# A change to a kernel

A Trainium2 kernel in raw Bass. Each change is traced through the code before it is run; then its result is given, and at the end why.

## The inputs

From the reference program:

~~~python
kernel_name = 'mk_flamingo_gated_d1_seqx_r2_9fb81b'
~~~

The reference program's inputs, by name, type and shape:

~~~text
x: float32 [4, 1024, 1024]
ctx_512: float32 [4, 1024, 256]
mask_SxS2_bk1: bool [1024, 1024]
mask_BxS2_bf0: bool [4, 1024]
g_xattn: float32 [1]
g_ffn: float32 [1]
L0_xattn_Wq: float32 [256, 256]
L0_xattn_bq: float32 [256]
L0_xattn_Wk: float32 [256, 256]
L0_xattn_bk: float32 [256]
L0_ffn_gate_w: float32 [64, 1024]
L0_ffn_wg: float32 [64, 1024, 384]
L0_ffn_wu: float32 [64, 1024, 384]
L0_ffn_wd: float32 [64, 384, 1024]
~~~

## The kernel

This version passes the check below. Parts that the changes do not touch are left out, as marked.

~~~python
from contextlib import ExitStack
import numpy as np
import concourse.bass as bass
from concourse import mybir
P = 128
ALU = mybir.AluOpType
ACT = mybir.ActivationFunctionType
F32 = mybir.dt.float32
BF16 = mybir.dt.bfloat16
I32 = mybir.dt.int32
U32 = mybir.dt.uint32
U8 = mybir.dt.uint8
MASKED = -1.0e30
LN_EPS = 1.0e-5
CAP = 256
TOPK = 8
class Chain:
    def __init__(self, eng, sem):
        self.eng, self.sem, self.base, self.n = eng, sem, 0, 0
    def mark(self, ins):
        ins.then_inc(self.sem, 1)
        self.n += 1
        return self.base + self.n
    def wait(self, value):
        self.eng.wait_ge(self.sem, value)
    def link(self, ins):
        self.wait(self.mark(ins))
    def enter(self, passes_before, per_pass):
        self.start = self.base + self.n
        self.base, self.n = self.start + passes_before * per_pass, 0
    def leave(self, passes, per_pass):
        assert self.n == per_pass, (self.n, per_pass)
        self.base, self.n = self.start + passes * per_pass, 0
def flamingo_moe(nc, x, ctxT, mask, kpm, g_x, g_f, wqT, bqT, wkT, bkT, gwT, wg, wu, wd, out):
    B, CP, CC, S = ctxT.shape
    T, H = x.shape
    E, _, KH, I = wg.shape
    MI = I // P
    TB = S // P
    NH = 512
    D = CC * P
    HW = H + E
    N = B * TB
    BIG = 65536.0
    KEY0 = BIG * E
    ROWS = T + CAP
    assert CP == P and KH * P == H == S and CAP == 2 * P and MI * P == I
    h_rows = nc.dram_tensor("h_rows", [ROWS, HW], F32, kind="Internal").ap()
    place_table = nc.dram_tensor("place_table", [CAP * E, 1], I32, kind="Internal").ap()
    with ExitStack() as ctx:
        def sem(name):
            return ctx.enter_context(nc.semaphore(name))
        def sb(name, shape, dt, where=ctx):
            return where.enter_context(nc.sbuf_tensor(name, shape, dt))
        raw_g = [sb(f"raw_g{u}", [P, KH, I], F32) for u in range(2)]
        raw_u = [sb(f"raw_u{u}", [P, KH, I], F32) for u in range(2)]
        raw_d = sb("raw_d", [P, MI, H], F32)
        ident = sb("ident", [P, P], F32)
        table = sb("table", [P, 2, E], I32)
        token_no = sb("token_no", [P, N], I32)
        where8 = [sb(f"where8_{i}", [P, TOPK], I32) for i in range(2)]
        a_mem = ExitStack()
        before = sb("before", [P, P], BF16, a_mem)
# ... lines 64 to 78 left out
        xb = [sb(f"xb{i}", [P, H], F32, a_mem) for i in range(4)]
        junk = sb("junk", [P, S], BF16, a_mem)
        zb = [sb(f"zb{i}", [P, S], F32, a_mem) for i in range(2)]
        hT = sb("hT", [P, KH, P], F32, a_mem)
        hrow = [sb(f"hrow{i}", [P, HW], F32, a_mem) for i in range(4)]
        xsum = sb("xsum", [P, 4], F32, a_mem)
        nmean = sb("nmean", [P, 4], F32, a_mem)
        xssq = sb("xssq", [P, 4], F32, a_mem)
# ... lines 87 to 89 left out
        nbias = [sb(f"nbias{i}", [P, 1], F32, a_mem) for i in range(2)]
# ... lines 91 to 100 left out
        ew = [sb(f"ew{i}", [P, E], F32, a_mem) for i in range(2)]
        q_ = sb("q_", [P, E], F32, a_mem)
        fits = sb("fits", [P, E], F32, a_mem)
# ... lines 104 to 106 left out
        r8 = sb("r8", [P, 2], F32, a_mem)
        a_mem.close()
        split_g = [sb(f"split_g{u}", [P, 2, KH, I], BF16) for u in range(2)]
        split_u = [sb(f"split_u{u}", [P, 2, KH, I], BF16) for u in range(2)]
        split_d = sb("split_d", [P, 2, MI, H], BF16)
        xg = [sb(f"xg{u}", [P, 2, HW], F32) for u in range(2)]
        xT = [sb(f"xT{u}", [P, KH, 2, CAP], BF16) for u in range(2)]
        g_idx = [sb(f"g_idx{u}", [P, 2], I32) for u in range(2)]
        s_idx = [sb(f"s_idx{u}", [P, 2], I32) for u in range(2)]
        wcol = [sb(f"wcol{u}", [P, 2], F32) for u in range(2)]
        sil = sb("sil", [P, MI, CAP], F32)
        prod = sb("prod", [P, MI, CAP], F32)
        act = [sb(f"act{u}", [P, 2, MI, CAP], BF16) for u in range(2)]
        ob = [sb(f"ob{u}", [P, 2, H], F32) for u in range(2)]
        consts_made = sem("consts_made")
# ... lines 122 to 124 left out
        rows_cleared = sem("rows_cleared")
# ... lines 126 to 150 left out
        routed = sem("routed")
        x1_stored = [sem(f"x1_stored{i}") for i in range(4)]
        h_stored = [sem(f"h_stored{i}") for i in range(4)]
        places_stored = [sem(f"places_stored{i}") for i in range(2)]
        table_loaded = sem("table_loaded")
# ... lines 156 to 163 left out
        d_high, d_low = sem("d_high"), sem("d_low")
        gathered = [sem(f"gathered{u}") for u in range(2)]
        wcol_ready = sem("wcol_ready")
        xT_done = sem("xT_done")
        xT_high = sem("xT_high")
        xT_out = sem("xT_out")
        gu_done = sem("gu_done")
        sil_done = sem("sil_done")
        act_ready = sem("act_ready")
        down_done = sem("down_done")
        down_out = sem("down_out")
        scattered = sem("scattered")
        CONSTS = 8
        SMALL = 3
        p_mem = ExitStack()
        ps = lambda name, shape, dt, where: where.enter_context(nc.psum_tensor(name, shape, dt))
        ps_s = ps("ps_s", [P, S], F32, p_mem)
        ps_t = ps("ps_t", [P, KH, P], F32, p_mem)
        ps_j = ps("ps_j", [P, NH], F32, p_mem)
        ps_l = ps("ps_l", [P, E], F32, p_mem)
        ps_p = ps("ps_p", [P, E], F32, p_mem)
        p_mem.close()
        ps_gu = [ps(f"ps_gu{m}", [P, 2, CAP], F32, ctx) for m in range(MI)]
        ps_x = [ps(f"ps_x{i}", [P, 2, CAP], F32, ctx) for i in range(2)]
        ps_d = [ps(f"ps_d{i}", [P, NH], F32, ctx) for i in range(3)]
        block = ctx.enter_context(nc.Block())
        CHUNKS = [(1, 0, 0), (1, 0, 1), (1, 1, 0), (1, 1, 1), (0, 0, 0), (0, 1, 0), (0, 0, 1), (0, 1, 1)]
        def attention_done(eng):
            eng.wait_ge(routed, N)
            for i in range(4):
                eng.wait_ge(x1_stored[i], 16 * N // 4)
                eng.wait_ge(h_stored[i], 16 * N // 4)
        @block.sync
        def _(sp):
            def load_ctx(b):
                sp.dma_start(ctx_sb[b % 2][:], ctxT[b]).then_inc(ctx_loaded[b % 2], 16)
            def load_kpm(b):
                sp.dma_start(kpm_u8[:], kpm[b].partition_broadcast(P)).then_inc(kpm_loaded, 16)
            def load_x(g):
                sp.dma_start(xb[g % 4][:], x[g * P:(g + 1) * P, :]).then_inc(x_loaded[g % 4], 16)
            def load_expert(e, u):
                sp.dma_start(raw_g[u][:], wg[bass.ds(e, 1)].rearrange("e p k i -> p (e k) i")).then_inc(g_loaded[u], 16)
                sp.dma_start(raw_u[u][:], wu[bass.ds(e, 1)].rearrange("e p k i -> p (e k) i")).then_inc(u_loaded[u], 16)
            def load_down(e):
                sp.dma_start(raw_d[:], wd[bass.ds(e, 1)].rearrange("e p m h -> p (e m) h")).then_inc(d_loaded, 16)
            def store_h(g):
                sp.wait_ge(routed, g + 1)
                sp.dma_start(h_rows[g * P:(g + 1) * P, :], hrow[g % 4][:]).then_inc(h_stored[g % 4], 16)
            sp.dma_start(w_qk[:, 1], wkT).then_inc(w_loaded, 16)
            sp.dma_start(b_qk[:, 1], bkT).then_inc(w_loaded, 16)
            load_ctx(0)
# ... lines 215 to 226 left out
            sp.wait_ge(consts_made, CONSTS)
            for half in range(2):
                r = slice(T + half * P, T + (half + 1) * P)
                sp.dma_start(h_rows[r, :], hrow[3][:]).then_inc(rows_cleared, 16)
                sp.dma_start(out[r, :], hrow[3][:, 0:H]).then_inc(rows_cleared, 16)
            sp.dma_start(place_table.rearrange("(p k) o -> p (k o)", p=P),
                         free_rows[:].rearrange("p t e -> p (t e)")).then_inc(rows_cleared, 16)
            for g in range(N):
                b, j = g // TB, g % TB
                sp.wait_ge(x1_ready, g + 1)
                sp.dma_start(out[g * P:(g + 1) * P, :], xb[g % 4][:]).then_inc(x1_stored[g % 4], 16)
                if g >= 2:
                    store_h(g - 2)
# ... lines 240 to 257 left out
                store_h(g)
            for i in range(2):
                sp.wait_ge(places_stored[i], 16 * TOPK * N // 2)
            sp.dma_start(table[:].rearrange("p t e -> p (t e)"),
                         place_table.rearrange("(p k) o -> p (k o)", p=P)).then_inc(table_loaded, 16)
            def expert(e, u, ahead):
                if ahead >= 1:
                    sp.wait_ge(d_low, 2 * e + 2)
                    load_down(e + 1)
                if ahead >= 2:
                    sp.wait_ge(g_low, 2 * e + 2)
                    sp.wait_ge(u_low, 2 * e + 2)
                    load_expert(e + 2, u)
# ... lines 271 to 276 left out
        def _(pe):
            def project(b, i):
                which, o, n = CHUNKS[i]
                bank = ps_t[:, 0:NH // P].rearrange("p k t -> p (k t)") if b == 0 and i % 2 else ps_j[:]
                pe.wait_ge(ctx_loaded[b % 2], 16 * (b // 2 + 1))
                behind = 8 * b + i - (1 if b == 0 else 0)
                if behind > 0:
                    pe.wait_ge(proj_out, behind)
                for k in range(CC):
                    mm = pe.matmul(bank, w_qk[:, which, k, o * P:(o + 1) * P], ctx_sb[b % 2][:, k, n * NH:(n + 1) * NH],
                                   start=(k == 0), stop=(k == CC - 1))
                mm.then_inc(proj_done, 1)
            def scores(g):
                b, j = g // TB, g % TB
                pe.wait_ge(proj_out, 8 * b + (6 if j < TB // 2 else 8))
                if g:
                    pe.wait_ge(scores_used, g)
                for n in range(S // NH):
                    for k in range(CC):
                        mm = pe.matmul(ps_s[:, n * NH:(n + 1) * NH], qk[b % 2][:, 0, k, j * P:(j + 1) * P],
                                       qk[b % 2][:, 1, k, n * NH:(n + 1) * NH], start=(k == 0), stop=(k == CC - 1))
                mm.then_inc(scores_done, 1)
            def turn_h(g):
                pe.wait_ge(h_done, g + 1)
                if g:
                    pe.wait_ge(hT_out, g)
                for k in range(KH):
                    mm = pe.transpose(ps_t[:, k, :], hrow[g % 4][:, k * P:(k + 1) * P], ident[:])
                mm.then_inc(hT_done, 1)
            def logits(g):
                pe.wait_ge(hT_out, g + 1)
                if g:
                    pe.wait_ge(chosen, g)
                for k in range(KH):
                    mm = pe.matmul(ps_l[:], hT[:, k, :], gw_sb[:, k, :], start=(k == 0), stop=(k == KH - 1))
                mm.then_inc(logits_done, 1)
            def positions(g):
                pe.wait_ge(chosen, g + 1)
                if g:
                    pe.wait_ge(routed, g)
                pe.matmul(ps_p[:], before[:], sel[g % 2][:], start=True, stop=False)
                pe.matmul(ps_p[:], ones[:], taken[g % 2][:], start=False, stop=True).then_inc(pos_done, 1)
            pe.wait_ge(w_loaded, 16 * 4)
            for i in range(6):
# ... lines 321 to 335 left out
                    turn_h(g)
                if g + TB < N:
                    project(g // TB + 1, g % TB)
            def turn(e, u, q, first=False):
                pe.wait_ge(gathered[u], 16 * (e - u) + 32)
                if not (first and q < 2):
                    pe.wait_ge(xT_out, 4 * e + q - 1)
                for kk in range(2):
                    for half in range(2):
                        at = (2 * q + kk) * P
                        mm = pe.transpose(ps_x[q % 2][:, kk, half * P:(half + 1) * P], xg[u][:, half, at:at + P], ident[:])
                mm.then_inc(xT_done, 1)
            PAIRS = ((0, 0), (0, 1), (1, 0))
            def gate_up(e, u, m, first=False):
                if not first:
                    pe.wait_ge(act_ready, MI * e - MI + m + 1)
                for t, w in ((0, split_g[u]), (1, split_u[u])):
                    if m == 0:
                        pe.wait_ge((g_low, u_low)[t], 2 * e + 2)
                    for k in range(KH):
                        if m == 0 and t == 0 and k % 2 == 0:
                            pe.wait_ge(xT_out, 4 * e + k // 2 + 1)
                        for wi, xi in PAIRS:
                            mm = pe.matmul(ps_gu[m][:, t, :], w[:, wi, k, m * P:(m + 1) * P], xT[u][:, k, xi, :],
                                           start=(k == 0 and (wi, xi) == (0, 0)),
                                           stop=(k == KH - 1 and (wi, xi) == (1, 0)))
                mm.then_inc(gu_done, 1)
            def down_part(u, n, ms):
                half, c = n // 2, n % 2
                for m in ms:
                    for wi, ai in PAIRS:
                        mm = pe.matmul(ps_d[n % 3][:], act[u][:, ai, m, half * P:(half + 1) * P],
                                       split_d[:, wi, m, c * NH:(c + 1) * NH],
                                       start=(m == 0 and (wi, ai) == (0, 0)),
                                       stop=(m == MI - 1 and (wi, ai) == (1, 0)))
                return mm
            def down(e, u, first=False):
                pe.wait_ge(d_low, 2 * e + 2)
                pe.wait_ge(act_ready, MI * e + MI - 1)
                for n in range(2):
                    if not first:
                        pe.wait_ge(down_out, 4 * e - 2 * n)
                    down_part(u, n, range(MI - 1))
                pe.wait_ge(act_ready, MI * e + MI)
                for n in range(2):
                    down_part(u, n, [MI - 1]).then_inc(down_done, 1)
                if not first:
                    pe.wait_ge(down_out, 4 * e - 1)
                down_part(u, 2, range(MI)).then_inc(down_done, 1)
                pe.wait_ge(down_out, 4 * e + 1)
                down_part(u, 3, range(MI)).then_inc(down_done, 1)
            def expert(e, u, first=False, last=False):
                for m in range(MI):
                    gate_up(e, u, m, first)
                    if m < 2 and not last:
                        turn(e + 1, 1 - u, 2 * m)
                        turn(e + 1, 1 - u, 2 * m + 1)
                down(e, u, first)
            attention_done(pe)
            for q in range(4):
                turn(0, 0, q, True)
            expert(0, 0, True)
            with pe.Fori(0, E // 2 - 1) as i:
                expert(2 * i + 1, 1)
                expert(2 * i + 2, 0)
            expert(E - 1, 1, False, True)
        @block.scalar
        def _(s):
            chain = Chain(s, act_chain)
            s.wait_ge(w_loaded, 16 * 4)
            def project_out(b, i):
                which, o, n = CHUNKS[i]
                bank = ps_t[:, 0:NH // P].rearrange("p k t -> p (k t)") if b == 0 and i % 2 else ps_j[:]
                s.wait_ge(proj_done, 8 * b + i + 1)
                if b >= 2 and i == 0:
                    s.wait_ge(scores_done, (b - 1) * TB)
                s.activation(qk[b % 2][:, which, o, n * NH:(n + 1) * NH], bank, ACT.Identity,
                             bias=b_qk[:, which, o:o + 1]).then_inc(proj_out, 1)
            def x_sum(g):
                s.wait_ge(x_loaded[g % 4], 16 * (g // 4 + 1))
                if g == 1:
                    s.wait_ge(x_summed, 1)
                if g >= 2:
                    s.wait_ge(x_squared, g)
                s.activation(junk[:], xb[g % 4][:], ACT.Identity, accum_out=xsum[:, g % 4:g % 4 + 1]).then_inc(x_summed, 1)
            def x_square(g):
                s.wait_ge(nmean_ready, g + 1)
                s.wait_ge(x_summed, max(g + 1, 2))
                s.activation(junk[:], xb[g % 4][:], ACT.Square, bias=nmean[:, g % 4:g % 4 + 1],
                             accum_out=xssq[:, g % 4:g % 4 + 1]).then_inc(x_squared, 1)
            def softmax(g):
                s.wait_ge(z_ready, g + 1)
                s.activation(zb[g % 2][:], zb[g % 2][:], ACT.Exp, bias=sc[g % 2][:, 2:3], scale=norm[1 - g % 2][:, 1:2],
                             accum_out=psum_p[:, g % 2:g % 2 + 1]).then_inc(exp_done, 1)
            def normalize(g):
                s.wait_ge(norm_ready, g + 2)
                if g >= 2:
                    s.wait_ge(h_done, g - 1)
                chain.link(s.activation(nbias[g % 2][:], sc[g % 2][:, 9:10], ACT.Copy, scale=norm[g % 2][:, 0:1]))
                if g == 3:
                    s.wait_ge(rows_cleared, 16 * 5)
                if g >= 4:
                    s.wait_ge(h_stored[g % 4], 16 * (g // 4))
                s.activation(hrow[g % 4][:, 0:H], xb[g % 4][:], ACT.Identity, bias=nbias[g % 2][:],
                             scale=norm[g % 2][:, 0:1]).then_inc(h_done, 1)
            def turned_out(g):
                s.wait_ge(hT_done, g + 1)
                if g:
                    s.wait_ge(logits_done, g)
                s.activation(hT[:], ps_t[:], ACT.Copy).then_inc(hT_out, 1)
            def expert_weights(g):
                u = g % 2
                s.wait_ge(chosen, g + 1)
                if g:
                    s.wait_ge(ew_done, g)
                s.activation(e8[:], top[u][:], ACT.Exp, bias=ntop[u][:], accum_out=e8sum[u][:])
                s.activation(ew[u][:], lg[u][:], ACT.Exp, bias=ntop[u][:]).then_inc(ew_done, 1)
            for i in range(6):
                project_out(0, i)
# ... lines 455 to 477 left out
            attention_done(s)
            def gate_high(e, u, part, first=False):
                s.wait_ge(g_loaded[u], 8 * (e - u) + 16)
                if not first:
                    s.wait_ge(gu_done, MI * e - MI)
                ks = slice(part * KH // 2, (part + 1) * KH // 2)
                s.activation(split_g[u][:, 0, ks], raw_g[u][:, ks], ACT.Copy).then_inc(g_high, 1)
            def up_high(e, u, part, first=False):
                s.wait_ge(u_loaded[u], 8 * (e - u) + 16)
                if not first:
                    s.wait_ge(gu_done, MI * e - MI)
                ks = slice(part * KH // 2, (part + 1) * KH // 2)
                s.activation(split_u[u][:, 0, ks], raw_u[u][:, ks], ACT.Copy).then_inc(u_high, 1)
            def down_high(e, part, first=False):
                s.wait_ge(d_loaded, 16 * e + 16)
                if not first:
                    s.wait_ge(down_done, 4 * e)
                cs = slice(part * NH, (part + 1) * NH)
                s.activation(split_d[:, 0, :, cs], raw_d[:, :, cs], ACT.Copy).then_inc(d_high, 1)
            def silu(e, m):
                s.wait_ge(gu_done, MI * e + m + 1)
                s.activation(sil[:, m], ps_gu[m][:, 0], ACT.Silu).then_inc(sil_done, 1)
            def turned_high(e, u, q):
                s.wait_ge(xT_done, 4 * e + q + 1)
                s.activation(xT[u][:, 2 * q:2 * q + 2, 0], ps_x[q % 2][:], ACT.Copy).then_inc(xT_high, 1)
            def rows_out(e, u, first=False):
                s.wait_ge(wcol_ready, e + 1)
                if not first:
                    s.wait_ge(scattered, 32 * e - 32)
                for n in range(4):
                    s.wait_ge(down_done, 4 * e + n + 1)
                    s.activation(ob[u][:, n // 2, n % 2 * NH:(n % 2 + 1) * NH], ps_d[n % 3][:], ACT.Copy,
                                 scale=wcol[u][:, n // 2:n // 2 + 1]).then_inc(down_out, 1)
            def expert(e, u, first=False, last=False):
                none_before = first and u == 0
                down_high(e, 0, none_before)
                down_high(e, 1, none_before)
                silu(e, 0)
                if not last:
                    turned_high(e + 1, 1 - u, 0)
                    turned_high(e + 1, 1 - u, 1)
                    gate_high(e + 1, 1 - u, 0, none_before)
                    gate_high(e + 1, 1 - u, 1, none_before)
                silu(e, 1)
                if not last:
                    turned_high(e + 1, 1 - u, 2)
                    turned_high(e + 1, 1 - u, 3)
                    up_high(e + 1, 1 - u, 0, none_before)
                silu(e, 2)
                if not last:
                    up_high(e + 1, 1 - u, 1, none_before)
                rows_out(e, u, first)
# ... lines 530 to 543 left out
        def _(v):
            chain = Chain(v, dve_chain)
            def minus_mean(g):
                v.wait_ge(x_summed, g + 1)
                v.tensor_scalar(nmean[:, g % 4:g % 4 + 1], xsum[:, g % 4:g % 4 + 1], -1.0 / H, None,
                                ALU.mult).then_inc(nmean_ready, 1)
            def x_variance(g):
                v.wait_ge(x_squared, g + 1)
                return v.tensor_scalar(sc[1 - g % 2][:, 7:8], xssq[:, g % 4:g % 4 + 1], D / H, D * LN_EPS, ALU.mult, ALU.add)
            def scaled_scores(g):
                v.wait_ge(nmean_ready, g + 1)
                v.wait_ge(scores_done, g + 1)
                v.scalar_tensor_tensor(zb[g % 2][:], xb[g % 4][:], nmean[:, g % 4:g % 4 + 1], ps_s[:], ALU.add,
                                       ALU.mult).then_inc(scores_used, 1)
            def key_mask(b):
                v.wait_ge(kpm_loaded, 16 * (b + 1))
                v.tensor_scalar(kpm_add[:], kpm_u8[:], MASKED, None, ALU.mult).then_inc(kpm_used, 1)
            def both(g):
                v.wait_ge(kpm_used, g // TB + 1)
                return chain.mark(v.tensor_tensor(both_add[:, g % 2], mask_add[:, g % TB], kpm_add[:], ALU.add))
            def route(g):
# ... lines 565 to 583 left out
                    v.wait_ge(places_stored[u], 16 * TOPK * (g // 2))
                chain.wait(r)
                chain.mark(v.tensor_scalar(where8[u][:], key8[:], -1.0, KEY0, ALU.mult, ALU.add))
                v.scalar_tensor_tensor(hrow[g % 4][:, H:HW], ew[u][:], r8[:, 1:2], fits[:], ALU.mult,
                                       ALU.mult).then_inc(routed, 1)
                yield
            def choose(g):
                u = g % 2
                v.wait_ge(logits_done, g + 1)
                if g >= 2:
                    v.wait_ge(ew_done, g - 1)
                t = chain.mark(v.tensor_copy(lg[u][:], ps_l[:]))
                yield
                chain.wait(t)
                t = chain.mark(v.max(top[u][:], lg[u][:]))
                yield
                chain.wait(t)
                t = chain.mark(v.match_replace(left[:], top[u][:], lg[u][:], -3.0e38))
                v.tensor_scalar(ntop[u][:], top[u][:, 0:1], -1.0, None, ALU.mult)
                yield
                chain.wait(t)
                if g >= 1:
                    v.wait_ge(pos_done, g)
                t = chain.mark(v.tensor_scalar(sel[u][:], left[:], -3.0e38, None, ALU.is_le))
                yield
                chain.wait(t)
                v.tensor_tensor(taken[1 - u][:], taken[u][:], sel[u][:], ALU.add).then_inc(chosen, 1)
                yield
            v.wait_ge(mask_loaded, 16)
            for j in range(TB):
                v.tensor_scalar(mask_add[:, j], mask_u8[:, j], MASKED, None, ALU.mult).then_inc(mask_used, 1)
            chain.mark(v.memset(taken[0][:], 0.0))
            key_mask(0)
# ... lines 617 to 624 left out
            for g in range(N):
# ... lines 626 to 646 left out
                v.wait_ge(x_squared, g + 1)
                v.scalar_tensor_tensor(xb[f][:], zb[u][:], c[:, 5:6], xb[f][:], ALU.mult, ALU.add).then_inc(x1_ready, 1)
                next(places, None)
                v.wait_ge(x1_ready, g + 1)
# ... lines 651 to 662 left out
                if g + 1 < N:
                    x_variance(g + 1)
                v.tensor_scalar(c[:, 6:7], c[:, 11:12], LN_EPS, None, ALU.add).then_inc(var_ready, 1)
                for _ in older:
                    pass
# ... lines 668 to 676 left out
            attention_done(v)
            def gate_low(e, u, part):
                v.wait_ge(g_high, 2 * e + part + 1)
                ks = slice(part * KH // 2, (part + 1) * KH // 2)
                v.tensor_tensor(split_g[u][:, 1, ks], raw_g[u][:, ks], split_g[u][:, 0, ks], ALU.subtract).then_inc(g_low, 1)
            def up_low(e, u, part):
                v.wait_ge(u_high, 2 * e + part + 1)
                ks = slice(part * KH // 2, (part + 1) * KH // 2)
                v.tensor_tensor(split_u[u][:, 1, ks], raw_u[u][:, ks], split_u[u][:, 0, ks], ALU.subtract).then_inc(u_low, 1)
            def down_low(e, part):
                v.wait_ge(d_high, 2 * e + part + 1)
                cs = slice(part * NH, (part + 1) * NH)
                v.tensor_tensor(split_d[:, 1, :, cs], raw_d[:, :, cs], split_d[:, 0, :, cs], ALU.subtract
                                ).then_inc(d_low, 1)
            def activate(e, u, m, first):
                v.wait_ge(sil_done, MI * e + m + 1)
                if m == 0 and not first:
                    v.wait_ge(down_done, 4 * e - 4)
                chain.link(v.tensor_tensor(prod[:, m], sil[:, m], ps_gu[m][:, 1], ALU.mult))
                chain.link(v.tensor_copy(act[u][:, 0, m], prod[:, m]))
                v.tensor_tensor(act[u][:, 1, m], prod[:, m], act[u][:, 0, m], ALU.subtract).then_inc(act_ready, 1)
            def turned_low(e, u, q):
                v.wait_ge(xT_high, 4 * e + q + 1)
                v.tensor_tensor(xT[u][:, 2 * q:2 * q + 2, 1], ps_x[q % 2][:], xT[u][:, 2 * q:2 * q + 2, 0], ALU.subtract
                                ).then_inc(xT_out, 1)
            def expert(e, u, first=False, last=False):
                down_low(e, 0)
                down_low(e, 1)
                activate(e, u, 0, first)
                if not last:
                    turned_low(e + 1, 1 - u, 0)
                    turned_low(e + 1, 1 - u, 1)
                    gate_low(e + 1, 1 - u, 0)
                    gate_low(e + 1, 1 - u, 1)
                activate(e, u, 1, first)
                if not last:
                    turned_low(e + 1, 1 - u, 2)
                    turned_low(e + 1, 1 - u, 3)
                    up_low(e + 1, 1 - u, 0)
                activate(e, u, 2, first)
                if not last:
                    up_low(e + 1, 1 - u, 1)
            for part in range(2):
                gate_low(0, 0, part)
            for part in range(2):
                up_low(0, 0, part)
            for q in range(4):
                turned_low(0, 0, q)
            expert(0, 0, True)
            expert(1, 1, True)
# ... lines 727 to 734 left out
        def _(p):
# ... lines 736 to 739 left out
            made = chain.mark(p.memset(before[:], 1.0))
            p.memset(hrow[3][:], 0.0).then_inc(consts_made, 1)
            p.iota(free_rows[:], pattern=[[1, 2], [0, E]], base=T, channel_multiplier=2).then_inc(consts_made, 1)
            p.iota(token_no[:], pattern=[[P, N]], base=0, channel_multiplier=1).then_inc(consts_made, 1)
            p.iota(expert_no[:], pattern=[[1, E]], base=0, channel_multiplier=0,
                   allow_small_or_imprecise_dtypes=True).then_inc(consts_made, 1)
            chain.wait(made)
            p.affine_select(out=ident[:], in_=ident[:], compare_op=ALU.not_equal, fill=1.0, base=0,
                            pattern=[[-1, P]], channel_multiplier=1).then_inc(consts_made, 1)
            p.affine_select(out=before[:], in_=before[:], compare_op=ALU.is_gt, fill=0.0, base=0,
                            pattern=[[1, P]], channel_multiplier=-1).then_inc(consts_made, 1)
            def x1_norm(g):
                u = g % 2
                p.wait_ge(var_ready, g + 2)
                if g >= 2:
                    p.wait_ge(h_done, g - 1)
                n = 2 if g + 1 < N else 1
                p.tensor_tensor(norm[u][:, 0:n], sc[u][:, 6:6 + n], half_pow[:, 0:n], ALU.pow).then_inc(norm_ready, 1)
            def scatter_places(g):
                u = g % 2
                p.wait_ge(routed, g + 1)
                for k in range(TOPK):
                    p.indirect_dma_start(
                        out=place_table, out_offset=bass.IndirectOffsetOnAxis(ap=where8[u][:, k:k + 1].bitcast(U32), axis=0),
                        in_=token_no[:, g:g + 1], in_offset=None, bounds_check=CAP * E - 1, oob_is_err=False,
                    ).then_inc(places_stored[u], 16)
            p.wait_ge(consts_made, CONSTS)
            p.wait_ge(var_ready, 1)
            p.tensor_tensor(norm[1][:, 1:2], sc[1][:, 7:8], half_pow[:, 0:1], ALU.pow).then_inc(norm_ready, 1)
            p.wait_ge(rows_cleared, 16 * 5)
            for g in range(N + 2):
                if g < N:
# ... lines 772 to 774 left out
            attention_done(p)
            for i in range(2):
                p.wait_ge(places_stored[i], 16 * TOPK * N // 2)
            p.wait_ge(table_loaded, 16)
            last_row = p.alloc_register("last_row")
            p.reg_mov(last_row, ROWS - 1)
            def hold():
                p.reg_alu(last_row, last_row, ROWS - 1, op=ALU.min)
            def gather(e, u):
                chain.link(p.tensor_copy(g_idx[u][:], table[:, :, bass.ds(e, 1)].rearrange("p t e -> p (t e)")))
                hold()
                for half in range(2):
                    p.indirect_dma_start(
                        out=xg[u][:, half, :], out_offset=None, in_=h_rows,
                        in_offset=bass.IndirectOffsetOnAxis(ap=g_idx[u][:, half:half + 1].bitcast(U32), axis=0),
                        bounds_check=last_row, oob_is_err=True,
                    ).then_inc(gathered[u], 16)
            def weights(e, u, first=False):
                p.wait_ge(gathered[u], 16 * (e - u) + 32)
                if not first:
                    p.wait_ge(down_out, 4 * e - 4)
                    p.wait_ge(scattered, 32 * e - 32)
                p.tensor_copy(wcol[u][:], xg[u][:, :, bass.ds(e + H, 1)].rearrange("p t e -> p (t e)")
                              ).then_inc(wcol_ready, 1)
                chain.link(p.tensor_copy(s_idx[u][:], g_idx[u][:]))
            def add_rows(e, u, first=False):
                if not first:
                    p.wait_ge(scattered, 32 * e)
                for half in range(2):
                    p.wait_ge(down_out, 4 * e + 2 * half + 2)
                    hold()
                    p.indirect_dma_start(
                        out=out, out_offset=bass.IndirectOffsetOnAxis(ap=s_idx[u][:, half:half + 1].bitcast(U32), axis=0),
                        in_=ob[u][:, half, :], in_offset=None, bounds_check=last_row, oob_is_err=True,
                        compute_op=ALU.add,
                    ).then_inc(scattered, 16)
            def expert(e, u, first=0, ahead=2):
                if ahead >= 2:
                    p.wait_ge(xT_done, 4 * e + 4)
                    p.wait_ge(wcol_ready, e + 1)
                    gather(e + 2, u)
                if ahead >= 1:
                    weights(e + 1, 1 - u, first == 1)
                add_rows(e, u, first == 1)
            gather(0, 0)
            gather(1, 1)
            weights(0, 0, True)
            expert(0, 0, 1)
            expert(1, 1)
            with p.Fori(1, E // 2 - 1) as i:
# ... lines 825 to 830 left out
def kernel(**inputs):
# ... lines 832 to 834 left out
    B, S, H = a["x"].shape
    E, _, I = a["L0_ffn_wg"].shape
    D = a["ctx_512"].shape[2]
    def tiles(w, axis):
        shape = w.shape[:axis] + (w.shape[axis] // P, P) + w.shape[axis + 1:]
        return w.reshape(shape).swapaxes(axis, axis + 1)
    arrays = {
        "x": a["x"].reshape(B * S, H),
        "ctxT": tiles(a["ctx_512"].transpose(0, 2, 1), 1),
        "mask": a["mask_SxS2_bk1"],
        "kpm": a["mask_BxS2_bf0"],
        "g_x": a["g_xattn"], "g_f": a["g_ffn"],
        "wqT": tiles(a["L0_xattn_Wq"].T, 0), "bqT": tiles(a["L0_xattn_bq"], 0),
        "wkT": tiles(a["L0_xattn_Wk"].T, 0), "bkT": tiles(a["L0_xattn_bk"], 0),
        "gwT": tiles(a["L0_ffn_gate_w"].T, 0),
        "wg": tiles(a["L0_ffn_wg"], 1), "wu": tiles(a["L0_ffn_wu"], 1), "wd": tiles(a["L0_ffn_wd"], 1),
    }
    nc = bacc.Bacc("TRN2", target_bir_lowering=False, num_devices=1)
    sent, aps = {}, []
    for name, v in arrays.items():
        v = np.ascontiguousarray(v)
        sent[f"in_{name}"] = v
        aps.append(nc.dram_tensor(f"in_{name}", v.shape, mybir.dt.from_np(v.dtype), kind="ExternalInput").ap())
    out = nc.dram_tensor("out", (B * S + CAP, H), F32, kind="ExternalOutput").ap()
# ... lines 859 to 862 left out
~~~

## The check

Each version is built for the chip and then run in the instruction-level simulator with its race detector on. The run must end, and the outputs must be finite and agree with the reference within bounds. A version can fail by a data race, a semaphore race, a deadlock, NaN or inf, wrong values, a read of memory that it has not written, or a refusal by the build. The simulator fills memory that was never written with NaN and refuses most reads of bytes that still belong to an earlier tile.

## Change 1, to the kernel above

~~~diff
--- before.py
+++ after.py
@@ -39,13 +39,19 @@
     TB = S // P
     NH = 512
     D = CC * P
-    HW = H + E
+    QS = 4
+    QH = H // QS
+    QW = QH + E
+    NB = QH // 32
+    NG = CAP // 32
     N = B * TB
     BIG = 65536.0
     KEY0 = BIG * E
     ROWS = T + CAP
     assert CP == P and KH * P == H == S and CAP == 2 * P and MI * P == I
-    h_rows = nc.dram_tensor("h_rows", [ROWS, HW], F32, kind="Internal").ap()
+    assert QS * 32 == P and NB == KH
+    h_rows = nc.dram_tensor("h_rows", [ROWS * QS, QW], F32, kind="Internal").ap()
+    h_whole = h_rows.rearrange("(t q) c -> t q c", q=QS)
     place_table = nc.dram_tensor("place_table", [CAP * E, 1], I32, kind="Internal").ap()
     with ExitStack() as ctx:
         def sem(name):
@@ -57,6 +63,8 @@
         raw_d = sb("raw_d", [P, MI, H], F32)
         ident = sb("ident", [P, P], F32)
         table = sb("table", [P, 2, E], I32)
+        piece_table = sb("piece_table", [P, NG, E], I32)
+        piece_no = sb("piece_no", [P, 1], F32)
         token_no = sb("token_no", [P, N], I32)
         where8 = [sb(f"where8_{i}", [P, TOPK], I32) for i in range(2)]
         a_mem = ExitStack()
@@ -80,7 +88,7 @@
         junk = sb("junk", [P, S], BF16, a_mem)
         zb = [sb(f"zb{i}", [P, S], F32, a_mem) for i in range(2)]
         hT = sb("hT", [P, KH, P], F32, a_mem)
-        hrow = [sb(f"hrow{i}", [P, HW], F32, a_mem) for i in range(4)]
+        hrow = [sb(f"hrow{i}", [P, QS, QW], F32, a_mem) for i in range(4)]
         xsum = sb("xsum", [P, 4], F32, a_mem)
         nmean = sb("nmean", [P, 4], F32, a_mem)
         xssq = sb("xssq", [P, 4], F32, a_mem)
@@ -109,9 +117,10 @@
         split_g = [sb(f"split_g{u}", [P, 2, KH, I], BF16) for u in range(2)]
         split_u = [sb(f"split_u{u}", [P, 2, KH, I], BF16) for u in range(2)]
         split_d = sb("split_d", [P, 2, MI, H], BF16)
-        xg = [sb(f"xg{u}", [P, 2, HW], F32) for u in range(2)]
+        xg = [sb(f"xg{u}", [P, NG, QW], F32) for u in range(2)]
+        xt = sb("xt", [P, KH, CAP], F32)
         xT = [sb(f"xT{u}", [P, KH, 2, CAP], BF16) for u in range(2)]
-        g_idx = [sb(f"g_idx{u}", [P, 2], I32) for u in range(2)]
+        g_idx = [sb(f"g_idx{u}", [P, NG], I32) for u in range(2)]
         s_idx = [sb(f"s_idx{u}", [P, 2], I32) for u in range(2)]
         wcol = [sb(f"wcol{u}", [P, 2], F32) for u in range(2)]
         sil = sb("sil", [P, MI, CAP], F32)
@@ -164,7 +173,8 @@
         d_high, d_low = sem("d_high"), sem("d_low")
         gathered = [sem(f"gathered{u}") for u in range(2)]
         wcol_ready = sem("wcol_ready")
-        xT_done = sem("xT_done")
+        pieces_made = sem("pieces_made")
+        turned = sem("turned")
         xT_high = sem("xT_high")
         xT_out = sem("xT_out")
         gu_done = sem("gu_done")
@@ -184,8 +194,7 @@
         ps_p = ps("ps_p", [P, E], F32, p_mem)
         p_mem.close()
         ps_gu = [ps(f"ps_gu{m}", [P, 2, CAP], F32, ctx) for m in range(MI)]
-        ps_x = [ps(f"ps_x{i}", [P, 2, CAP], F32, ctx) for i in range(2)]
-        ps_d = [ps(f"ps_d{i}", [P, NH], F32, ctx) for i in range(3)]
+        ps_d = [ps(f"ps_d{i}", [P, NH], F32, ctx) for i in range(4)]
         block = ctx.enter_context(nc.Block())
         CHUNKS = [(1, 0, 0), (1, 0, 1), (1, 1, 0), (1, 1, 1), (0, 0, 0), (0, 1, 0), (0, 0, 1), (0, 1, 1)]
         def attention_done(eng):
@@ -208,7 +217,7 @@
                 sp.dma_start(raw_d[:], wd[bass.ds(e, 1)].rearrange("e p m h -> p (e m) h")).then_inc(d_loaded, 16)
             def store_h(g):
                 sp.wait_ge(routed, g + 1)
-                sp.dma_start(h_rows[g * P:(g + 1) * P, :], hrow[g % 4][:]).then_inc(h_stored[g % 4], 16)
+                sp.dma_start(h_whole[g * P:(g + 1) * P], hrow[g % 4][:]).then_inc(h_stored[g % 4], 16)
             sp.dma_start(w_qk[:, 1], wkT).then_inc(w_loaded, 16)
             sp.dma_start(b_qk[:, 1], bkT).then_inc(w_loaded, 16)
             load_ctx(0)
@@ -227,8 +236,8 @@
             sp.wait_ge(consts_made, CONSTS)
             for half in range(2):
                 r = slice(T + half * P, T + (half + 1) * P)
-                sp.dma_start(h_rows[r, :], hrow[3][:]).then_inc(rows_cleared, 16)
-                sp.dma_start(out[r, :], hrow[3][:, 0:H]).then_inc(rows_cleared, 16)
+                sp.dma_start(h_whole[r], hrow[3][:]).then_inc(rows_cleared, 16)
+                sp.dma_start(out[r, :].rearrange("t (q c) -> t q c", q=QS), hrow[3][:, :, 0:QH]).then_inc(rows_cleared, 16)
             sp.dma_start(place_table.rearrange("(p k) o -> p (k o)", p=P),
                          free_rows[:].rearrange("p t e -> p (t e)")).then_inc(rows_cleared, 16)
             for g in range(N):
@@ -258,8 +267,10 @@
                 store_h(g)
             for i in range(2):
                 sp.wait_ge(places_stored[i], 16 * TOPK * N // 2)
-            sp.dma_start(table[:].rearrange("p t e -> p (t e)"),
-                         place_table.rearrange("(p k) o -> p (k o)", p=P)).then_inc(table_loaded, 16)
+            for q in range(QS):
+                sp.dma_start(piece_table[q * 32:(q + 1) * 32], place_table.rearrange("(g r e) o -> r g (e o)", r=32, e=E)
+                             ).then_inc(table_loaded, 16)
+            sp.dma_start(table[:], place_table.rearrange("(t p e) o -> p t (e o)", p=P, e=E)).then_inc(table_loaded, 16)
             def expert(e, u, ahead):
                 if ahead >= 1:
                     sp.wait_ge(d_low, 2 * e + 2)
@@ -301,7 +312,7 @@
                 if g:
                     pe.wait_ge(hT_out, g)
                 for k in range(KH):
-                    mm = pe.transpose(ps_t[:, k, :], hrow[g % 4][:, k * P:(k + 1) * P], ident[:])
+                    mm = pe.transpose(ps_t[:, k, :], hrow[g % 4][:, k // 2, k % 2 * P:(k % 2 + 1) * P], ident[:])
                 mm.then_inc(hT_done, 1)
             def logits(g):
                 pe.wait_ge(hT_out, g + 1)
@@ -336,15 +347,6 @@
                     turn_h(g)
                 if g + TB < N:
                     project(g // TB + 1, g % TB)
-            def turn(e, u, q, first=False):
-                pe.wait_ge(gathered[u], 16 * (e - u) + 32)
-                if not (first and q < 2):
-                    pe.wait_ge(xT_out, 4 * e + q - 1)
-                for kk in range(2):
-                    for half in range(2):
-                        at = (2 * q + kk) * P
-                        mm = pe.transpose(ps_x[q % 2][:, kk, half * P:(half + 1) * P], xg[u][:, half, at:at + P], ident[:])
-                mm.then_inc(xT_done, 1)
             PAIRS = ((0, 0), (0, 1), (1, 0))
             def gate_up(e, u, m, first=False):
                 if not first:
@@ -364,7 +366,7 @@
                 half, c = n // 2, n % 2
                 for m in ms:
                     for wi, ai in PAIRS:
-                        mm = pe.matmul(ps_d[n % 3][:], act[u][:, ai, m, half * P:(half + 1) * P],
+                        mm = pe.matmul(ps_d[n][:], act[u][:, ai, m, half * P:(half + 1) * P],
                                        split_d[:, wi, m, c * NH:(c + 1) * NH],
                                        start=(m == 0 and (wi, ai) == (0, 0)),
                                        stop=(m == MI - 1 and (wi, ai) == (1, 0)))
@@ -374,31 +376,25 @@
                 pe.wait_ge(act_ready, MI * e + MI - 1)
                 for n in range(2):
                     if not first:
-                        pe.wait_ge(down_out, 4 * e - 2 * n)
+                        pe.wait_ge(down_out, 4 * e - 3 + n)
                     down_part(u, n, range(MI - 1))
                 pe.wait_ge(act_ready, MI * e + MI)
                 for n in range(2):
                     down_part(u, n, [MI - 1]).then_inc(down_done, 1)
-                if not first:
-                    pe.wait_ge(down_out, 4 * e - 1)
-                down_part(u, 2, range(MI)).then_inc(down_done, 1)
-                pe.wait_ge(down_out, 4 * e + 1)
-                down_part(u, 3, range(MI)).then_inc(down_done, 1)
-            def expert(e, u, first=False, last=False):
+                for n in range(2, 4):
+                    if not first:
+                        pe.wait_ge(down_out, 4 * e - 3 + n)
+                    down_part(u, n, range(MI)).then_inc(down_done, 1)
+            def expert(e, u, first=False):
                 for m in range(MI):
                     gate_up(e, u, m, first)
-                    if m < 2 and not last:
-                        turn(e + 1, 1 - u, 2 * m)
-                        turn(e + 1, 1 - u, 2 * m + 1)
                 down(e, u, first)
             attention_done(pe)
-            for q in range(4):
-                turn(0, 0, q, True)
             expert(0, 0, True)
             with pe.Fori(0, E // 2 - 1) as i:
                 expert(2 * i + 1, 1)
                 expert(2 * i + 2, 0)
-            expert(E - 1, 1, False, True)
+            expert(E - 1, 1)
         @block.scalar
         def _(s):
             chain = Chain(s, act_chain)
@@ -436,7 +432,7 @@
                     s.wait_ge(rows_cleared, 16 * 5)
                 if g >= 4:
                     s.wait_ge(h_stored[g % 4], 16 * (g // 4))
-                s.activation(hrow[g % 4][:, 0:H], xb[g % 4][:], ACT.Identity, bias=nbias[g % 2][:],
+                s.activation(hrow[g % 4][:, :, 0:QH], xb[g % 4][:].rearrange("p (q c) -> p q c", q=QS), ACT.Identity, bias=nbias[g % 2][:],
                              scale=norm[g % 2][:, 0:1]).then_inc(h_done, 1)
             def turned_out(g):
                 s.wait_ge(hT_done, g + 1)
@@ -498,15 +494,15 @@
                 s.wait_ge(gu_done, MI * e + m + 1)
                 s.activation(sil[:, m], ps_gu[m][:, 0], ACT.Silu).then_inc(sil_done, 1)
             def turned_high(e, u, q):
-                s.wait_ge(xT_done, 4 * e + q + 1)
-                s.activation(xT[u][:, 2 * q:2 * q + 2, 0], ps_x[q % 2][:], ACT.Copy).then_inc(xT_high, 1)
+                s.wait_ge(turned, 4 * e + q + 1)
+                s.activation(xT[u][:, 2 * q:2 * q + 2, 0], xt[:, 2 * q:2 * q + 2], ACT.Copy).then_inc(xT_high, 1)
             def rows_out(e, u, first=False):
-                s.wait_ge(wcol_ready, e + 1)
+                s.wait_ge(wcol_ready, QS * e + QS)
                 if not first:
                     s.wait_ge(scattered, 32 * e - 32)
                 for n in range(4):
                     s.wait_ge(down_done, 4 * e + n + 1)
-                    s.activation(ob[u][:, n // 2, n % 2 * NH:(n % 2 + 1) * NH], ps_d[n % 3][:], ACT.Copy,
+                    s.activation(ob[u][:, n // 2, n % 2 * NH:(n % 2 + 1) * NH], ps_d[n][:], ACT.Copy,
                                  scale=wcol[u][:, n // 2:n // 2 + 1]).then_inc(down_out, 1)
             def expert(e, u, first=False, last=False):
                 none_before = first and u == 0
@@ -584,8 +580,8 @@
                     v.wait_ge(places_stored[u], 16 * TOPK * (g // 2))
                 chain.wait(r)
                 chain.mark(v.tensor_scalar(where8[u][:], key8[:], -1.0, KEY0, ALU.mult, ALU.add))
-                v.scalar_tensor_tensor(hrow[g % 4][:, H:HW], ew[u][:], r8[:, 1:2], fits[:], ALU.mult,
-                                       ALU.mult).then_inc(routed, 1)
+                v.scalar_tensor_tensor(hrow[g % 4][:, :, QH:QW], ew[u][:].unsqueeze(1).to_broadcast([P, QS, E]), r8[:, 1:2],
+                                       fits[:].unsqueeze(1).to_broadcast([P, QS, E]), ALU.mult, ALU.mult).then_inc(routed, 1)
                 yield
             def choose(g):
                 u = g % 2
@@ -695,31 +691,57 @@
                 chain.link(v.tensor_tensor(prod[:, m], sil[:, m], ps_gu[m][:, 1], ALU.mult))
                 chain.link(v.tensor_copy(act[u][:, 0, m], prod[:, m]))
                 v.tensor_tensor(act[u][:, 1, m], prod[:, m], act[u][:, 0, m], ALU.subtract).then_inc(act_ready, 1)
+            def turn(e, u, q):
+                v.wait_ge(gathered[u], 16 * NG * (e - u) // 2 + 16 * NG)
+                if not (isinstance(e, int) and e == 0):
+                    v.wait_ge(xT_out, 4 * e + q - 3)
+                v.transpose(xt[:, 2 * q:2 * q + 2].rearrange("p b (g r) -> p b g r", r=32),
+                            xg[u][:, :, 64 * q:64 * q + 64].rearrange("p g (b i) -> p b g i", i=32)).then_inc(turned, 1)
+            def weights(e, u, first=False):
+                if not first:
+                    v.wait_ge(down_out, 4 * e - 4)
+                for q in range(QS):
+                    r = slice(q * 32, (q + 1) * 32)
+                    v.tensor_copy(wcol[u][r], xg[u][r, q::QS, bass.ds(e + QH, 1)].rearrange("p t e -> p (t e)")
+                                  ).then_inc(wcol_ready, 1)
             def turned_low(e, u, q):
                 v.wait_ge(xT_high, 4 * e + q + 1)
-                v.tensor_tensor(xT[u][:, 2 * q:2 * q + 2, 1], ps_x[q % 2][:], xT[u][:, 2 * q:2 * q + 2, 0], ALU.subtract
+                v.tensor_tensor(xT[u][:, 2 * q:2 * q + 2, 1], xt[:, 2 * q:2 * q + 2], xT[u][:, 2 * q:2 * q + 2, 0], ALU.subtract
                                 ).then_inc(xT_out, 1)
             def expert(e, u, first=False, last=False):
                 down_low(e, 0)
                 down_low(e, 1)
                 activate(e, u, 0, first)
                 if not last:
+                    turn(e + 1, 1 - u, 0)
+                    turn(e + 1, 1 - u, 1)
+                    gate_low(e + 1, 1 - u, 0)
                     turned_low(e + 1, 1 - u, 0)
                     turned_low(e + 1, 1 - u, 1)
-                    gate_low(e + 1, 1 - u, 0)
                     gate_low(e + 1, 1 - u, 1)
                 activate(e, u, 1, first)
                 if not last:
+                    turn(e + 1, 1 - u, 2)
+                    turn(e + 1, 1 - u, 3)
+                    weights(e + 1, 1 - u, first and u == 0)
+                    up_low(e + 1, 1 - u, 0)
                     turned_low(e + 1, 1 - u, 2)
                     turned_low(e + 1, 1 - u, 3)
-                    up_low(e + 1, 1 - u, 0)
                 activate(e, u, 2, first)
                 if not last:
                     up_low(e + 1, 1 - u, 1)
+            for q in range(QS):
+                chain.link(v.memset(piece_no[q * 32:(q + 1) * 32], float(q)))
+            v.wait_ge(table_loaded, 16 * (QS + 1))
+            v.tensor_scalar(piece_table[:].rearrange("p g e -> p (g e)"), piece_table[:].rearrange("p g e -> p (g e)"),
+                            float(QS), piece_no[:], ALU.mult, ALU.add).then_inc(pieces_made, 1)
             for part in range(2):
                 gate_low(0, 0, part)
             for part in range(2):
                 up_low(0, 0, part)
+            for q in range(4):
+                turn(0, 0, q)
+            weights(0, 0, True)
             for q in range(4):
                 turned_low(0, 0, q)
             expert(0, 0, True)
@@ -775,28 +797,28 @@
             attention_done(p)
             for i in range(2):
                 p.wait_ge(places_stored[i], 16 * TOPK * N // 2)
-            p.wait_ge(table_loaded, 16)
+            p.wait_ge(table_loaded, 16 * (QS + 1))
+            p.wait_ge(pieces_made, 1)
             last_row = p.alloc_register("last_row")
             p.reg_mov(last_row, ROWS - 1)
+            last_piece = p.alloc_register("last_piece")
+            p.reg_mov(last_piece, QS * ROWS - 1)
             def hold():
                 p.reg_alu(last_row, last_row, ROWS - 1, op=ALU.min)
+                p.reg_alu(last_piece, last_piece, QS * ROWS - 1, op=ALU.min)
             def gather(e, u):
-                chain.link(p.tensor_copy(g_idx[u][:], table[:, :, bass.ds(e, 1)].rearrange("p t e -> p (t e)")))
+                chain.link(p.tensor_copy(g_idx[u][:], piece_table[:, :, bass.ds(e, 1)].rearrange("p g e -> p (g e)")))
                 hold()
-                for half in range(2):
+                for g in range(NG):
                     p.indirect_dma_start(
-                        out=xg[u][:, half, :], out_offset=None, in_=h_rows,
-                        in_offset=bass.IndirectOffsetOnAxis(ap=g_idx[u][:, half:half + 1].bitcast(U32), axis=0),
-                        bounds_check=last_row, oob_is_err=True,
+                        out=xg[u][:, g, :], out_offset=None, in_=h_rows,
+                        in_offset=bass.IndirectOffsetOnAxis(ap=g_idx[u][:, g:g + 1].bitcast(U32), axis=0),
+                        bounds_check=last_piece, oob_is_err=True,
                     ).then_inc(gathered[u], 16)
-            def weights(e, u, first=False):
-                p.wait_ge(gathered[u], 16 * (e - u) + 32)
+            def rows(e, u, first=False):
                 if not first:
-                    p.wait_ge(down_out, 4 * e - 4)
                     p.wait_ge(scattered, 32 * e - 32)
-                p.tensor_copy(wcol[u][:], xg[u][:, :, bass.ds(e + H, 1)].rearrange("p t e -> p (t e)")
-                              ).then_inc(wcol_ready, 1)
-                chain.link(p.tensor_copy(s_idx[u][:], g_idx[u][:]))
+                chain.link(p.tensor_copy(s_idx[u][:], table[:, :, bass.ds(e, 1)].rearrange("p t e -> p (t e)")))
             def add_rows(e, u, first=False):
                 if not first:
                     p.wait_ge(scattered, 32 * e)
@@ -810,15 +832,15 @@
                     ).then_inc(scattered, 16)
             def expert(e, u, first=0, ahead=2):
                 if ahead >= 2:
-                    p.wait_ge(xT_done, 4 * e + 4)
-                    p.wait_ge(wcol_ready, e + 1)
+                    p.wait_ge(turned, 4 * e + 4)
+                    p.wait_ge(wcol_ready, QS * e + QS)
                     gather(e + 2, u)
                 if ahead >= 1:
-                    weights(e + 1, 1 - u, first == 1)
+                    rows(e + 1, 1 - u, first == 1)
                 add_rows(e, u, first == 1)
             gather(0, 0)
             gather(1, 1)
-            weights(0, 0, True)
+            rows(0, 0, True)
             expert(0, 0, 1)
             expert(1, 1)
             with p.Fori(1, E // 2 - 1) as i:
@@ -838,6 +860,8 @@
     def tiles(w, axis):
         shape = w.shape[:axis] + (w.shape[axis] // P, P) + w.shape[axis + 1:]
         return w.reshape(shape).swapaxes(axis, axis + 1)
+    def by_quarter(w):
+        return w.reshape(E, 4, H // 128, 32, I).transpose(0, 1, 3, 2, 4).reshape(E, P, H // P, I)
     arrays = {
         "x": a["x"].reshape(B * S, H),
         "ctxT": tiles(a["ctx_512"].transpose(0, 2, 1), 1),
@@ -847,7 +871,7 @@
         "wqT": tiles(a["L0_xattn_Wq"].T, 0), "bqT": tiles(a["L0_xattn_bq"], 0),
         "wkT": tiles(a["L0_xattn_Wk"].T, 0), "bkT": tiles(a["L0_xattn_bk"], 0),
         "gwT": tiles(a["L0_ffn_gate_w"].T, 0),
-        "wg": tiles(a["L0_ffn_wg"], 1), "wu": tiles(a["L0_ffn_wu"], 1), "wd": tiles(a["L0_ffn_wd"], 1),
+        "wg": by_quarter(a["L0_ffn_wg"]), "wu": by_quarter(a["L0_ffn_wu"]), "wd": tiles(a["L0_ffn_wd"], 1),
     }
     nc = bacc.Bacc("TRN2", target_bir_lowering=False, num_devices=1)
     sent, aps = {}, []
~~~

### Trace

1. The diff, in order.
 - Constants: QS=4, QH, QW, NB, NG=8; `h_rows` becomes [ROWS*4, QW], with the view `h_whole`.
 - SBUF: `piece_table`, `piece_no` and `xt` are new; `hrow`, `xg` and `g_idx` get new shapes.
 - Semaphores: `xT_done` goes; `pieces_made` and `turned` come. PSUM: `ps_x` goes and `ps_d` has 4 banks.
 - SP: `store_h`, the clearing stores and the table loads (5 DMAs).
 - PE: the `turn_h` slices; `turn` is removed; the `down` waits change.
 - ScalarE: the `hrow` write; `turned_high` reads `xt`; `wcol_ready` is counted in fours.
 - VectorE: the routed write, `turn`, `weights`, `turned_low`, `piece_no` and the piece arithmetic.
 - Pool: 8 gathers per expert, `rows`, and the waits in `expert`. Host: `by_quarter` for wg and wu.

2. Shapes. NB == KH gives H/128 = QH/32, true for H=4·QH. The literal `m` calls 0, 1, 2 in the experts give MI=3 and I=384. The down part's two 512-column chunks give H=1024, so KH=8 and QH=256. The assert holds.

3. Slot numbering: did it stay consistent? `free_rows` is T+2p+t stored at index p·2E+t·E+e, so index = slot·E+e. `"(g r e) o -> r g (e o)"` gives slot g·32+r; `"(t p e) o -> p t (e o)"` gives slot t·128+p. Both read the same order. `piece_table[q*32+r, g, e]` becomes 4·row+q, computed in fp32 with values far below 2^24 for a token table of this kind. The largest legal index is 4·ROWS-1 = `last_piece`. Piece q of row t in `h_whole` is row 4t+q, so this agrees.

4. The transpose. The input is viewed as [p, b, g, i], the output as [p, b, g, r]. The Trainium skill states that VectorE transposes independent 32×32 blocks. Block (quarter qq, b, g) sends `xg[qq*32+r, g, b*32+i]` to `xt[qq*32+i, b, g*32+r]`. Partition qq·32+i, k=b therefore holds hidden column qq·256+b·32+i. `by_quarter` reshapes to (q, b, i), then orders (q, i, b): the same partition and the same k. In each call, 64 columns are 2 blocks, so q=0..3 fill k=0..7. Both 4-D views have three free dims and an innermost run of 32. The values match.

5. Weights and scatter rows. For quarter q, `xg[u][r, q::QS, ...]` takes g=q and q+4: slots q·32+r and 128+q·32+r. `wcol[q*32+r, half]` is thus slot half·128+partition, the rows of `act[..., half*P:...]` and of `table[:, half, e]` in `s_idx`. The weight column is copied into all four pieces by the routed write over [P,4,E], and cleared rows are zero through the full memset of `hrow[3]`. Agreement holds.

6. Who writes `piece_table`? Four loads of 32 partitions, then `v.wait_ge(table_loaded, 16 * (QS + 1))` = 80. Five DMAs give exactly 80, so no partial count passes. `piece_no` is filled by four linked memsets before use, at partitions 0, 32, 64, 96. The in-place scaling then increments `pieces_made`, which Pool waits for before its first gather. SP issues these loads after `places_stored`, and VectorE waits there after finishing routing; nothing printed makes SP need later VectorE work first.

7. Gather counts. Wait value is 128·(e-u)/2+128: e=0 → 128, e=1,u=1 → 128, e=2 → 256, e=E-1 → 64·(E-2)+128 = 64E. Eight DMAs of 16 give 128 per gather, E/2 gathers per buffer give 64E. Could a shared semaphore pass early, as the skill's DMA page warns for in-flight DMAs? Gather e+2 into the same buffer follows `turned >= 4*e+4`, which follows the full wait, so only the total can meet it. The loop form has `//` on a runtime expression; whether the builder takes it is not printed, and stays a small risk.

8. Overwrite of `xg` and `g_idx`. Pool waits `turned, 4*e + 4` and `wcol_ready, QS * e + QS` before `gather(e+2)`. Those are exactly the four transposes and four copies that read `xg[u]`, and `turned` also proves that the earlier DMAs consumed `g_idx`. For e=0: 4 and 4, supplied by the prologue.

9. Reuse of the single `xt`. `turn(e,q)` waits `xT_out, 4*e+q-3`. `turned_low(e-1,q)` is count 4(e-1)+q+1, the same number. It itself follows `xT_high`, hence ScalarE's read. For e=1,q=0 the value is 1; for q=3 it is 4; e=0 has no predecessor. Both readers are covered.

10. The removed PE transposes carried an order: `xT_done` used to prove older matmuls done with `xT`. Is ScalarE's write of `xT[1-u]` now loose? `turned_high(e+1,...)` comes after `silu(e,0)`, which waited `gu_done >= 3e+1`. The skill says matmuls complete in program order, so all of `gate_up(e-1)` has read that buffer. The low half follows through `xT_high`. The suspicion fails.

11. PSUM: 3+4=7 banks. `down(e)` waits `down_out >= 4e-3+n` before bank n; the reader `rows_out(e-1,n)` is number 4(e-1)+n+1, equal. For e=1, n=0..3 waits 1..4. ScalarE reads bank n only after `down_done` for that n, while later groups use other banks.

12. `wcol` and `s_idx` reuse. `weights(e+1)` waits `down_out >= 4e`, all of `rows_out(e-1)`. For expert 1 called with first=True and u=1, `first and u == 0` is false, so `weights(2)` waits 4. `rows(e+1)` waits `scattered >= 32e`, the scatter of e-1 on the same buffer. Pool still links once in `gather` and once in `rows`, so its chain count per pass is unchanged.

13. Cycles. VectorE in expert e needs `gather(e+1)`, issued in Pool's expert e-1, after `add_rows(e-2)`, which needs `down_out` 4e-4, from ScalarE's expert e-2. `weights(e+1)` needs `rows_out(e-1)`, earlier on ScalarE. Within an expert, `turn` 0,1 precede `gate_low` 0, whose `g_high` follows `turned_high` 0,1. Likewise `turn` 2,3 precede `up_low` 0. Every need points backwards.

14. Space. Expert phase: raw 61,440, split 61,440, `xg` 16,384+64E, `xt` 8,192, `xT` 16,384, `sil`, `prod` and `act` 12,288, `ob` 16,384, `ident` 512: about 193,000+104E against about 208 KiB, about 199,700 at E=64. The attention phase grows by 80E for `hrow` and `piece_table` plus a few bytes; its total cannot be formed because lines are left out. Routing lines are partly left out too, but only the final write changed, and its wait position is kept.

15. Weighing. Layouts, counts and orders close. The riskiest new access is the lone `xt`, closed by `v.wait_ge(xT_out, 4 * e + q - 3)`. What remains is builder acceptance: the 4-D transpose views, the runtime `//`, the broadcast operands and the attention-phase space. The forecast is a pass, with a build refusal as the likeliest alternative.

Verdict before the run: it passes the check (chance of passing: 77 in 100).

### Result

The version passed the check.

## Why change 1 passed

A near version failed with a data race:

~~~text
RaceCondition: Serialization hazard (Pool instruction with Q7 core 2 writing SBUF partitions 32-47 then Pool instruction with Q7 core 0 writing SBUF partitions 32-47): the earlier instruction is Pool instruction #13 and engine Pool is only synchronized with Pool instructions through #4 when the current instruction issues; two Q7 cores both reading, or both writing, the same 16 SBUF partitions at the same time can corrupt data and hang the Pool engine (seen on trn2 hardware). Make the Pool engine wait for the earlier instruction's completion before it issues the current one.
Earlier instruction:
[cut]
~~~

From that version to this one (the hunks that bear on the fault; 4 others are left out):

~~~diff
--- before.py
+++ after.py
@@ -698,4 +698,11 @@
                 v.transpose(xt[:, 2 * q:2 * q + 2].rearrange("p b (g r) -> p b g r", r=32),
                             xg[u][:, :, 64 * q:64 * q + 64].rearrange("p g (b i) -> p b g i", i=32)).then_inc(turned, 1)
+            def weights(e, u, first=False):
+                if not first:
+                    v.wait_ge(down_out, 4 * e - 4)
+                for q in range(QS):
+                    r = slice(q * 32, (q + 1) * 32)
+                    v.tensor_copy(wcol[u][r], xg[u][r, q::QS, bass.ds(e + QH, 1)].rearrange("p t e -> p (t e)")
+                                  ).then_inc(wcol_ready, 1)
             def turned_low(e, u, q):
                 v.wait_ge(xT_high, 4 * e + q + 1)
@@ -723,5 +731,6 @@
                 if not last:
                     up_low(e + 1, 1 - u, 1)
-            v.wait_ge(pieces_made, QS)
+            for q in range(QS):
+                chain.link(v.memset(piece_no[q * 32:(q + 1) * 32], float(q)))
             v.wait_ge(table_loaded, 16 * (QS + 1))
             v.tensor_scalar(piece_table[:].rearrange("p g e -> p (g e)"), piece_table[:].rearrange("p g e -> p (g e)"),
@@ -756,6 +766,4 @@
             p.iota(expert_no[:], pattern=[[1, E]], base=0, channel_multiplier=0,
                    allow_small_or_imprecise_dtypes=True).then_inc(consts_made, 1)
-            for q in range(QS):
-                p.memset(piece_no[q * 32:(q + 1) * 32], float(q)).then_inc(pieces_made, 1)
             chain.wait(made)
             p.affine_select(out=ident[:], in_=ident[:], compare_op=ALU.not_equal, fill=1.0, base=0,
@@ -808,13 +816,7 @@
                         bounds_check=last_piece, oob_is_err=True,
                     ).then_inc(gathered[u], 16)
-            def weights(e, u, first=False):
-                p.wait_ge(gathered[u], 16 * NG * (e - u) // 2 + 16 * NG)
+            def rows(e, u, first=False):
                 if not first:
-                    p.wait_ge(down_out, 4 * e - 4)
                     p.wait_ge(scattered, 32 * e - 32)
-                for q in range(QS):
-                    r = slice(q * 32, (q + 1) * 32)
-                    p.tensor_copy(wcol[u][r], xg[u][r, q::QS, bass.ds(e + QH, 1)].rearrange("p t e -> p (t e)")
-                                  ).then_inc(wcol_ready, 1)
                 chain.link(p.tensor_copy(s_idx[u][:], table[:, :, bass.ds(e, 1)].rearrange("p t e -> p (t e)")))
             def add_rows(e, u, first=False):
~~~

The easiest place to break was where new work on 32-partition slices runs. Cutting rows into quarters needs writes that start at partitions 32, 64 and 96. This version puts them on VectorE: `chain.link(v.memset(piece_no[q * 32:(q + 1) * 32], float(q)))` and `v.tensor_copy(wcol[u][r], ...)`. Every Pool compute instruction printed here then starts at partition 0, so each Q7 core keeps its own 16 partitions.

The near version ran `p.memset(piece_no[q * 32:(q + 1) * 32], float(q))` on Pool, after the full-height `p.iota(expert_no[:], ...)` and before `chain.wait(made)`. Cores are counted from the operand's start partition. A start of 0 gives partitions 32-47 to core 2; a start of 32 gives them to core 0. That is the pair the message reports, with Pool synchronized only through #4 while the earlier instruction is #13. The later one is likely the q=1 memset and the earlier one likely that iota. The buffers may differ: the message's rule concerns two cores on the same 16 partitions, not the same bytes.

The Pool `weights` copies had the same form; the following full-height `s_idx` copy would likely meet the rule too (not run). The data side holds through `v.wait_ge(xT_out, 4 * e + q - 3)` for the lone `xt`.

On a chip. No chip run of this version is shown, and a pass in the simulator leaves that open.

The trace in hindsight. The forecast was right. Steps 3 to 5 settle the piece layout and steps 8 to 13 the reuse orders; step 9 decides for `xt`, with waits of 1 to 4 for e=1. The gap is the Pool core rule: step 6 notes memsets at partitions 0, 32, 64, 96 without asking why their engine matters, so the risk shown by the near version was not closed. The pass settles the doubts of steps 7, 14 and 15: the runtime `//`, the attention-phase space, the 4-D transpose views and the broadcast operands were accepted. Steps 3 and 14 rested partly on left-out lines.

To carry over. When a change cuts a tile into 32-partition slices, check which engine writes them: on Pool, a compute operand starting at partition 32 gives its partitions to other Q7 cores than a full-height one, so the earlier instruction must be waited for.
